# Respreading the prologue's bank work (score maxima, value projection, output bias) and moving the ACT-issued key-stack DMAs to the sync queue

A Trainium2 kernel in raw Bass, reviewed for correctness before it was run.

## The reference

~~~python
import numpy as np
import jax
import jax.numpy as jnp
def _softmax(x, axis=-1):
    return jax.nn.softmax(x, axis=axis)
def _gelu(x):
    return jax.nn.gelu(x, approximate=True)
def _silu(x):
    return jax.nn.silu(x)
def _sigmoid(x):
    return jax.nn.sigmoid(x)
def _layernorm(x, axis=-1, eps=1e-05):
    m = jnp.mean(x, axis=axis, keepdims=True)
    v = jnp.var(x, axis=axis, keepdims=True)
    return (x - m) / jnp.sqrt(v + eps)
def _scatter_add(tgt, idx, src, axis=0):
    return tgt.at[idx].add(src)
def _segment_sum(src, seg, n):
    return jax.ops.segment_sum(src, seg, n)
kernel_name = 'mk_conv_seq_d2_conv_nchw512_r2_c2f2f8'
def setup_inputs(seed: int=0):
    np.random.seed(seed)
    _w = jnp.asarray
    def _rec_inputs():
        import jax
        import jax.numpy as jnp
        _gk = jax.random.key(seed)
        x = -0.0002928 + 1 * jax.random.normal(jax.random.fold_in(_gk, 1), (8, 256, 32, 32), jnp.float32)
        return x
    x = _rec_inputs()
    def _L0_conv_setup():
        import jax, jax.numpy as jnp
        import numpy as np
        NUM_HEADS = 8
        NUM_GROUPS = 32
        EPS = 1e-05
        key = jax.random.key(seed)
        ks = jax.random.split(key, 7)
        B, C, Hs, Ws = (8, 256, 32, 32)
        x = jax.random.normal(ks[0], (B, C, Hs, Ws), jnp.float32)
        gn_w = 1.0 + 0.02 * jax.random.normal(ks[1], (C,), jnp.float32)
        gn_b = 0.02 * jax.random.normal(ks[2], (C,), jnp.float32)
        qkv_w = 0.02 * jax.random.normal(ks[3], (3 * C, C), jnp.float32)
        qkv_b = 0.02 * jax.random.normal(ks[4], (3 * C,), jnp.float32)
        proj_w = 0.02 * jax.random.normal(ks[5], (C, C), jnp.float32)
        proj_b = 0.02 * jax.random.normal(ks[6], (C,), jnp.float32)
        return {'x': x, 'gn_w': gn_w, 'gn_b': gn_b, 'qkv_w': qkv_w, 'qkv_b': qkv_b, 'proj_w': proj_w, 'proj_b': proj_b}
    _L0_conv_all = _L0_conv_setup()
    _L0_conv_in = {k: v for k, v in _L0_conv_all.items() if k in ('gn_w', 'gn_b', 'qkv_w', 'qkv_b', 'proj_w', 'proj_b')}
    del _L0_conv_all
    def _L1_conv_setup():
        import jax, jax.numpy as jnp
        import numpy as np
        key = jax.random.key(seed)
        k1, k2, k3, k4, k5 = jax.random.split(key, 5)
        B, C, H, W = (4, 256, 32, 32)
        Cq = C // 8
        x = jax.random.normal(k1, (B, C, H, W), dtype=jnp.float32)
        Wq = jax.random.normal(k2, (Cq, C), dtype=jnp.float32) * (1.0 / np.sqrt(C))
        Wk = jax.random.normal(k3, (Cq, C), dtype=jnp.float32) * (1.0 / np.sqrt(C))
        Wv = jax.random.normal(k4, (C, C), dtype=jnp.float32) * (1.0 / np.sqrt(C))
        gamma = jax.random.normal(k5, (1,), dtype=jnp.float32) * 0.1
        return {'x': x, 'Wq': Wq, 'Wk': Wk, 'Wv': Wv, 'gamma': gamma}
    _L1_conv_all = _L1_conv_setup()
    _L1_conv_in = {k: v for k, v in _L1_conv_all.items() if k in ('Wq', 'Wk', 'Wv', 'gamma')}
    del _L1_conv_all
    return {'x': x, 'L0_conv_gn_w': _L0_conv_in['gn_w'], 'L0_conv_gn_b': _L0_conv_in['gn_b'], 'L0_conv_qkv_w': _L0_conv_in['qkv_w'], 'L0_conv_qkv_b': _L0_conv_in['qkv_b'], 'L0_conv_proj_w': _L0_conv_in['proj_w'], 'L0_conv_proj_b': _L0_conv_in['proj_b'], 'L1_conv_Wq': _L1_conv_in['Wq'], 'L1_conv_Wk': _L1_conv_in['Wk'], 'L1_conv_Wv': _L1_conv_in['Wv'], 'L1_conv_gamma': _L1_conv_in['gamma']}
def reference(x, L0_conv_gn_w, L0_conv_gn_b, L0_conv_qkv_w, L0_conv_qkv_b, L0_conv_proj_w, L0_conv_proj_b, L1_conv_Wq, L1_conv_Wk, L1_conv_Wv, L1_conv_gamma):
    import jax
    import jax.numpy as jnp
    def _L0_conv_ref(x, gn_w, gn_b, qkv_w, qkv_b, proj_w, proj_b):
        import jax, jax.numpy as jnp
        import numpy as np
        NUM_HEADS = 8
        NUM_GROUPS = 32
        EPS = 1e-05
        B, C = (x.shape[0], x.shape[1])
        T = int(np.prod(x.shape[2:]))
        xr = x.reshape(B, C, T)
        g = xr.reshape(B, NUM_GROUPS, -1)
        mu = g.mean(axis=-1, keepdims=True)
        var = g.var(axis=-1, keepdims=True)
        h = ((g - mu) * jax.lax.rsqrt(var + EPS)).reshape(B, C, T)
        h = h * gn_w[:, None] + gn_b[:, None]
        qkv = jnp.einsum('oc,bct->bot', qkv_w, h) + qkv_b[:, None]
        ch = C // NUM_HEADS
        qkv = qkv.reshape(B * NUM_HEADS, 3 * ch, T)
        q, k, v = (qkv[:, :ch], qkv[:, ch:2 * ch], qkv[:, 2 * ch:])
        scale = 1.0 / jnp.sqrt(jnp.sqrt(jnp.asarray(ch, q.dtype)))
        w = jnp.einsum('bct,bcs->bts', q * scale, k * scale)
        w = jax.nn.softmax(w.astype(jnp.float32), axis=-1).astype(q.dtype)
        a = jnp.einsum('bts,bcs->bct', w, v).reshape(B, C, T)
        out = jnp.einsum('oc,bct->bot', proj_w, a) + proj_b[:, None]
        return (xr + out).reshape(x.shape)
    def _L1_conv_ref(x, Wq, Wk, Wv, gamma):
        import jax, jax.numpy as jnp
        import numpy as np
        b, c, h, w = x.shape
        n = h * w
        xf = x.reshape(b, c, n)
        q = jnp.einsum('oc,bcn->bno', Wq, xf)
        k = jnp.einsum('oc,bcn->bon', Wk, xf)
        v = jnp.einsum('oc,bcn->bon', Wv, xf)
        energy = jnp.einsum('bno,bom->bnm', q, k)
        attn = jax.nn.softmax(energy, axis=-1)
        out = jnp.einsum('bcj,bij->bci', v, attn)
        out = out.reshape(b, c, h, w)
        return gamma.reshape(()) * out + x
    def _gn(v, G=32, eps=1e-05):
        B_, C_, H_, W_ = v.shape
        g = v.reshape(B_, G, C_ // G, H_, W_)
        m = jnp.mean(g, axis=(2, 3, 4), keepdims=True)
        s = jnp.var(g, axis=(2, 3, 4), keepdims=True)
        return ((g - m) / jnp.sqrt(s + eps)).reshape(v.shape)
    def _ln_c(v, eps=1e-06):
        m = jnp.mean(v, axis=1, keepdims=True)
        s = jnp.var(v, axis=1, keepdims=True)
        return (v - m) / jnp.sqrt(s + eps)
    def _ln_t(v, eps=1e-05):
        m = jnp.mean(v, axis=-1, keepdims=True)
        s = jnp.var(v, axis=-1, keepdims=True)
        return (v - m) / jnp.sqrt(s + eps)
    def _to_tokens(v):
        B_, C_, H_, W_ = v.shape
        return v.reshape(B_, C_, H_ * W_).transpose(0, 2, 1)
    def _from_tokens(t, like):
        B_, C_, H_, W_ = like.shape
        return t.transpose(0, 2, 1).reshape(B_, C_, H_, W_)
    x = _L0_conv_ref(x, L0_conv_gn_w, L0_conv_gn_b, L0_conv_qkv_w, L0_conv_qkv_b, L0_conv_proj_w, L0_conv_proj_b)
    x = _L1_conv_ref(x, L1_conv_Wq, L1_conv_Wk, L1_conv_Wv, L1_conv_gamma)
    return x
_drawn_inputs = setup_inputs
def setup_inputs(seed=0):
    import zlib
    import numpy as np
    out = dict(_drawn_inputs(seed))
    spreads = {}
    factors = {'L0_conv_gn_w': 8.0,
     'L0_conv_gn_b': 8.0,
     'L0_conv_qkv_w': 8.0,
     'L0_conv_qkv_b': 8.0,
     'L0_conv_proj_w': 7.49,
     'L0_conv_proj_b': 49.869}
    for name, (base, spread) in spreads.items():
        noise = np.random.default_rng([zlib.crc32(name.encode()), seed]).standard_normal(out[name].shape)
        drawn = base * np.exp(spread * noise) if base else spread * noise
        out[name] = jnp.asarray(drawn.astype(out[name].dtype))
    for name, factor in factors.items():
        out[name] = (out[name] * factor).astype(out[name].dtype)
    return out
~~~

## The kernel before

This version passed the check below.

Parts that the change does not touch are left out, as marked.

~~~python
from contextlib import ExitStack
import concourse.bass as bass
from concourse import mybir
F32 = mybir.dt.float32
F32R = mybir.dt.float32r
I32 = mybir.dt.int32
ACT = mybir.ActivationFunctionType
ALU = mybir.AluOpType
AX = mybir.AxisListType
P = 128
B, C, T = 8, 256, 1024
KT = C // P
HEADS, CH = 8, 32
GROUPS = 2
GH = HEADS // GROUPS
HALF = T // 2
SB = T // P
QUARTER = T // 4
EPS = 1e-5
NEWTON = 3
SCALE = float(CH) ** -0.25
HI_HI_LO = 3 * CH
ROWS = HI_HI_LO + 2
L0_UNITS, L1_UNITS = 64, 8
SLOTS = L0_UNITS + L1_UNITS
STACK_DMAS = 6 * GH
PRING = 6
L1_AT = 48
PIECES, PIECES1 = 4, 2
PIECE = HALF // PIECES
def spread(plan, start, end, entries):
    for i, e in enumerate(entries):
        plan[start + i * (end - start) // len(entries)].append(e)
def max_entries(g, c):
    return [("M", g, c, j, tb, h) for j in range(GH) for tb in range(4) for h in range(2)] + [("MC", g, c), ("T", g, c)]
def plan_of(kind):
    plan = [[] for _ in range(SLOTS)]
    before, after = kind != "first", kind in ("first", "steady")
    chunk = {(g, c): max_entries(g, c) for g in range(GROUPS) for c in range(2)}
    maxima1 = [("M1", tb, h) for tb in range(SB) for h in range(2)] + [("MC1",), ("T1",)]
    qk = [[("QK", t, g, n) if n < 2 else ("HL", t, g) for t in range(2) for n in range(3)] for g in range(GROUPS)]
    early = 16
    def sums(g, c, at):
        plan[at].append(("SUM", g, c))
        for p in range(PIECES):
            plan[at + 1 + p].append(("R", g, c, p))
    def sums1():
        for c in range(4):
            at = L1_AT + 4 + 2 * c
            plan[at].append(("SUM1", c))
            for p in range(PIECES1):
                plan[at + 1 + p].append(("R1", c, p))
    if kind == "prologue":
        plan[0] = [("BN", 0), ("BN", 1), ("AGG",), ("G1",), ("G2",), ("NORM",), ("H", 0), ("H", 1)]
        plan[1] = qk[0]
        plan[2] = [e for e in qk[1] if e[0] == "QK"] + [("VT", 0, q) for q in range(2)] + [("PB",)]
        plan[3] = chunk[0, 0]
        plan[4] = [("HL", 0, 1), ("HL", 1, 1)] + chunk[0, 1][:early]
        return plan
    if kind != "first":
        plan[0] += [("A", 3, 0), ("A", 3, 1)]
    if kind == "epilogue":
        plan[2] += [("P", m, 0) for m in range(KT)] + [("QK1", 0), ("VT1", 0), ("VT1", 1)]
        sums(1, 1, 3)
        plan[8] += [("P", m, 1) for m in range(KT)] + [("QK1", 1), ("VT1", 2), ("VT1", 3)] + maxima1
        sums1()
        return plan
    if before:
        sums(1, 1, 2)
        spread(plan, 7, 13, [("P", m, n) for n in range(2) for m in range(KT)] + [("QK1", n) for n in range(2)])
        spread(plan, 28, 29, [("VT1", 0)])
        spread(plan, 33, 47, [("VT1", q) for q in range(1, 4)])
    spread(plan, 3, 7, [("VT", 1, q) for q in range(2)])
    if after:
        for at, e in ((10, ("BN", 0)), (12, ("BN", 1)), (14, ("AGG",)), (15, ("G1",)), (16, ("G2",)), (17, ("NORM",)),
                      (19, ("H", 0)), (20, ("H", 1))):
            plan[at].append(e)
        spread(plan, 24, 36, [e for e in qk[0] if e[0] == "QK"])
        spread(plan, 34, 38, [("HL", t, 0) for t in range(2)])
        spread(plan, 58, 64, qk[1][:3])
        spread(plan, 64, 70, qk[1][3:])
        spread(plan, 42, 43, [("VT", 0, 0)])
        spread(plan, 57, 58, [("VT", 0, 1)])
    for ci, n in enumerate((14, 30, 46)):
        for pair in range(2):
            plan[n + 1 + pair].append(("A", ci, pair))
    sums(0, 0, 18)
    sums(0, 1, 35)
    sums(1, 0, 50)
    if before:
        sums1()
    spread(plan, 0, 9, chunk[0, 1][early:])
    spread(plan, 9, 27, chunk[1, 0])
    if before:
        spread(plan, 21, 43, maxima1)
    spread(plan, 27, 46, chunk[1, 1])
    if after:
        spread(plan, 46, 62, chunk[0, 0])
        spread(plan, 63, 72, chunk[0, 1][:early])
    return plan
NO_BANK = ("MC", "MC1", "BN", "AGG", "NORM", "H", "HL", "A", "R", "R1")
SCALAR_USES = ("QK", "VT", "VT1", "SUM", "SUM1")
def attention(nc, x, qkv_wT, qkv_b, gn_w, gn_b, proj_wT, proj_b, wqT, wkT, wvT, gamma, ident_in, gavg_in, out):
    x_v = x.rearrange("b (k p) t -> b p k t", p=P)
    out_v = out.rearrange("b (k p) t -> b p k t", p=P)
    kinds = ("prologue", "first", "steady", "last", "epilogue")
    plans = {k: plan_of(k) for k in kinds}
    banks = {k: [e for slot in plans[k] for e in slot if e[0] not in NO_BANK] for k in kinds}
    place = {k: {e: i for i, e in enumerate(banks[k])} for k in kinds}
    users = {"w": lambda e: True, "a": lambda e: e[0] in SCALAR_USES, "d": lambda e: e[0] not in SCALAR_USES}
    size = {u: {k: sum(map(of, banks[k])) for k in kinds} for u, of in users.items()}
    turn = {k: {e: sum(map(users["a" if e[0] in SCALAR_USES else "d"], banks[k][:i + 1]))
                for i, e in enumerate(banks[k])} for k in kinds}
    def w_base(kind, b, user="w"):
        n = size[user]
        if kind == "prologue":
            return 0
        if kind == "first":
            return n["prologue"]
        steady = n["prologue"] + n["first"] - n["steady"]
        if kind == "epilogue":
            return steady + n["steady"] * (B - 1) + n["last"]
        return n["steady"] * b + steady
    with ExitStack() as ctx:
        def sb(name, shape, dt=F32):
            return ctx.enter_context(nc.sbuf_tensor(name, shape, dt))
        def sem(name):
            return ctx.enter_context(nc.semaphore(name))
        wqkv = sb("wqkv", [P, KT, 3 * C])
        wproj = sb("wproj", [P, KT, C])
        wqk1 = sb("wqk1", [P, KT, 2 * CH])
        wv1 = sb("wv1", [P, KT, C])
        qkvb = sb("qkvb", [P, 3 * KT])
        qkbs = sb("qkbs", [P, 4])
        gnw = sb("gnw", [P, KT])
        gnb = sb("gnb", [P, KT])
        projb = sb("projb", [P, KT])
        outb = sb("outb", [P, KT])
        gam = sb("gam", [P, 1])
        ident = sb("ident", [P, P])
        gavg = sb("gavg", [P, P])
        ones = sb("ones", [P, P])
        xa = sb("xa", [P, KT, T])
        h = sb("h", [P, KT, T])
        y = sb("y", [P, KT, T])
        part_hi = sb("part_hi", [P, 2, T], F32R)
        part_lo = sb("part_lo", [P, 2, T])
        qs = [sb(f"qs{g}", [P, GH, T], F32R) for g in range(GROUPS)]
        ks = [sb(f"ks{g}", [P, GH, T], F32R) for g in range(GROUPS)]
        qs1 = sb("l1_qs", [P, T], F32R)
        ks1 = sb("l1_ks", [P, T], F32R)
        vt = sb("vt", [P, SB, C])
        vt1 = sb("l1_vt", [P, SB, C])
        probs = sb("probs", [P, PRING, T])
        acc = sb("acc", [P, 2, 2, T])
        attn = sb("attn", [P, KT, T])
        raw1 = sb("raw1", [P, 4, KT, QUARTER])
        rec = sb("rec", [P, HALF])
        rec1 = sb("rec1", [P, 2, QUARTER])
        acc1 = acc[:, 1, 0, :]
        bst = sb("bst", [P, KT, 2, 6])
        mv = sb("mv", [P, KT, 2])
        mu = sb("mu", [P, KT])
        dev = sb("dev", [P, KT])
        dev2 = sb("dev2", [P, KT])
        vpd = sb("vpd", [P, KT])
        rstd = sb("rstd", [P, KT])
        var = sb("var", [P, KT])
        half = sb("half", [P, KT], I32)
        aff_a = sb("aff_a", [P, KT])
        mua = sb("mua", [P, KT])
        aff_b = sb("aff_b", [P, KT])
        carry = sb("carry", [P, 1])
        mpart = sb("mpart", [P, 16, 2])
        mcol = sb("mcol", [P, 16])
        mpart1 = sb("mpart_l1", [P, SB, 2])
        mcol1 = sb("mcol_l1", [P, SB])
        mrow = [[sb(f"mrow{g}{c}", [16, 2, P], F32R) for c in range(2)] for g in range(GROUPS)]
        mrow1 = sb("mrow1", [SB, 2, P], F32R)
        st = ctx.enter_context(nc.psum_tensor("st", [P, 2, T], F32))
        work = ctx.enter_context(nc.psum_tensor("work", [P, 3, HALF], F32))
        pv = ctx.enter_context(nc.psum_tensor("pv", [P, HALF], F32))
# ... lines 183 to 192 left out
        s_wa = sem("s_wa")
        s_part = sem("s_part")
        s_scaled = sem("s_scaled")
        s_hi = sem("s_hi")
        s_hi1 = sem("s_hi1")
        s_stack = [sem(f"s_stack{g}") for g in range(GROUPS)]
# ... lines 199 to 213 left out
        s_copy1 = sem("s_copy1")
        s_add0 = sem("s_add0")
        s_addv = sem("s_addv")
        s_add1 = sem("s_add1")
        s_rec = sem("s_rec")
        s_norm = sem("s_norm")
        s_done1 = sem("s_done1")
        s_rec1 = sem("s_rec1")
        s_sc1 = sem("s_sc1")
        s_out = [sem(f"s_out{c}") for c in range(4)]
        ADDS0 = 12 * 4
        ADDS1 = 3 * 4
        L1_CHUNK = L1_AT // 16
        def wait_used(eng, e, kind, b):
            if e[0] in SCALAR_USES:
                eng.wait_ge(s_wa, w_base(kind, b, "a") + turn[kind][e])
            else:
                eng.wait_ge(s_wd, w_base(kind, b, "d") + turn[kind][e])
        def unit_use(n):
            if L1_AT <= n < L1_AT + L1_UNITS:
                return 1, n - L1_AT
            return 0, (n if n < L1_AT else n - L1_UNITS)
        def wait_unit_done(eng, sem0, sem1, n, b):
            layer, i = unit_use(n)
            if layer:
                eng.wait_ge(sem1, L1_UNITS * (b - 1) + i + 1)
            else:
                eng.wait_ge(sem0, L0_UNITS * b + i + 1)
        def wait_added(eng, i, b):
            ci, blk, pair = i // 16, i % 16 // 2, i % 2
            if blk == SB - 1:
                eng.wait_ge(s_addv, 8 * b + 2 * ci + pair + 1)
            else:
                eng.wait_ge(s_add0, ADDS0 * b + 12 * ci + 2 * (max(blk, 1) - 1) + pair + 1)
        def last_slot(ci):
            return 16 * ci + 15 + (L1_UNITS if ci >= L1_CHUNK else 0)
        def slots_of(kind):
            if kind == "prologue":
                return []
            if kind == "epilogue":
                return list(range(L1_AT, L1_AT + L1_UNITS))
            return [n for n in range(SLOTS) if kind != "first" or not L1_AT <= n < L1_AT + L1_UNITS]
        def stack_rows(eng, g, t, rows=(0, 1, 2), done=None):
            stack = (qs, ks)[t][g]
            hi, lo = part_hi[:, t, :].bitcast(F32), part_lo[:, t, :]
            for r in rows:
                src = ((hi, hi, lo) if t == 0 else (hi, lo, hi))[r]
                for j in range(GH):
                    eng.dma_start(stack[CH * r:CH * (r + 1), j, :].bitcast(F32),
                                  src[CH * j:CH * (j + 1), :]).then_inc(done or s_stack[g], 16)
        def run_steps(eng, step):
            step("prologue", -1)
            step("first", 0)
            with eng.Fori(1, B - 1) as b:
                step("steady", b)
            step("last", B - 1)
            step("epilogue", B)
        block = ctx.enter_context(nc.Block())
        @block.sync
        def _(sp):
            for k in range(KT):
                sp.dma_start(xa[:, k, :], x_v[0, :, k, :]).then_inc(s_x, 16)
            for dst, src in ((gavg[:, :], gavg_in), (gnw[:, :], gn_w), (gnb[:, :], gn_b), (qkvb[:, :], qkv_b)):
                sp.dma_start(dst, src).then_inc(s_norm_const, 16)
            for dst, src in ((wqkv[:, :, :], qkv_wT.rearrange("(k p) o -> p k o", p=P)),
                             (ident[:, :], ident_in),
                             (wproj[:, :, :], proj_wT.rearrange("(k p) o -> p k o", p=P)),
                             (wqk1[:, :, 0:CH], wqT.rearrange("(k p) o -> p k o", p=P)),
                             (wqk1[:, :, CH:2 * CH], wkT.rearrange("(k p) o -> p k o", p=P)),
                             (wv1[:, :, :], wvT.rearrange("(k p) o -> p k o", p=P)),
                             (projb[:, :], proj_b), (gam[:, :], gamma)):
                sp.dma_start(dst, src).then_inc(s_const, 16)
            for c in range(4):
                sp.sem_inc(s_out[c], 16)
            def max_rows(g, c, kind, b):
                wait_used(sp, ("T", g, c), kind, b)
                for part in range(2):
                    r = HI_HI_LO + part
                    for j in range(GH):
                        dst = qs[g][r:r + 1, j, c * HALF:(c + 1) * HALF].bitcast(F32).rearrange("o (t x) -> o t x", x=P)
                        sp.dma_start(dst, mrow[g][c][4 * j:4 * j + 4, part, :].bitcast(F32)).then_inc(s_mrow[g][c], 16)
            def step(kind, b):
                if kind == "prologue":
                    sp.wait_ge(s_hi, 1)
                    stack_rows(sp, 0, 0, (0,))
                    sp.wait_ge(s_part, 1)
                    stack_rows(sp, 0, 0, (2,))
                    max_rows(0, 0, kind, b)
                    return
                if kind != "epilogue":
                    sp.wait_ge(s_wd, w_base(kind, b, "d"))
                    sp.wait_ge(s_part, 4 * b + 4)
                    for t in range(2):
                        stack_rows(sp, 1, t)
                if kind in ("first", "steady"):
                    sp.wait_ge(s_h, KT * (b + 1))
                    for k in range(KT):
                        sp.dma_start(xa[:, k, :], x_v[b + 1, :, k, :]).then_inc(s_x, 16)
                if kind == "first":
                    sp.dma_start(y[:, :, :], x_v[0]).then_inc(s_y, 16)
                if kind != "epilogue":
                    max_rows(0, 1, kind, b)
                if kind == "epilogue" or kind == "last" or kind == "steady":
                    wait_used(sp, ("QK1", 1), kind, b)
                    hi, lo = h[:, 0, :], h[:, 1, :]
                    for stack, p0, rows in ((qs1, 0, (hi, hi, lo)), (ks1, CH, (hi, lo, hi))):
                        for r, src in enumerate(rows):
                            sp.dma_start(stack[CH * r:CH * (r + 1), :].bitcast(F32), src[p0:p0 + CH, :]).then_inc(s_stack1, 16)
                if kind != "epilogue":
                    max_rows(1, 0, kind, b)
                if kind in ("first", "steady"):
                    sp.wait_ge(s_part, 4 * b + 6)
                    for t in range(2):
                        stack_rows(sp, 0, t)
                if kind != "first":
                    wait_used(sp, ("T1",), kind, b)
                    for part in range(2):
                        r = HI_HI_LO + part
                        dst = qs1[r:r + 1, :].bitcast(F32).rearrange("o (t x) -> o t x", x=P)
                        sp.dma_start(dst, mrow1[:, part, :].bitcast(F32)).then_inc(s_mrow1, 16)
                if kind != "epilogue":
                    max_rows(1, 1, kind, b)
                if kind != "first":
                    for c in range(4):
                        sp.wait_ge(s_done1, 4 * PIECES1 * (b - 1) + PIECES1 * (c + 1))
                        sp.dma_start(out_v[b - 1, :, :, c * QUARTER:(c + 1) * QUARTER],
                                     raw1[:, c, :, :]).then_inc(s_out[c], 16)
                if kind in ("steady", "last"):
                    sp.dma_start(y[:, :, :], x_v[b]).then_inc(s_y, 16)
                if kind in ("first", "steady"):
                    max_rows(0, 0, kind, b)
            run_steps(sp, step)
            for c in range(4):
                sp.wait_ge(s_out[c], 16 * (B + 1))
        @block.tensor
        def _(pe):
            mm = nc.tensor.matmul
            def scores_by_key(n, kind, b):
                layer, i = unit_use(n)
                if kind == "epilogue" and n < L1_AT + 2:
                    pe.wait_ge(s_exp0, L0_UNITS * B)
                elif n >= 2:
                    before = n - 2
                    if kind == "first" and L1_AT <= before < L1_AT + L1_UNITS:
                        before -= L1_UNITS
                    wait_unit_done(pe, s_exp0, s_exp1, before, b)
                elif kind != "first":
                    pe.wait_ge(s_exp0, L0_UNITS * b - 1 + n)
                if layer:
                    c, part = i // 2, i % 2
                    if i == 0:
                        pe.wait_ge(s_mrow1, 32 * b)
                    for q in range(4):
                        s0 = (4 * part + q) * P
                        last = mm(st[:, n % 2, q * QUARTER:(q + 1) * QUARTER], ks1[0:ROWS, s0:s0 + P],
                                  qs1[0:ROWS, c * QUARTER:(c + 1) * QUARTER], start=True, stop=True)
                    last.then_inc(s_st1, 1)
                    return
                g, c, blk, pair = i // 32, i // 16 % 2, i % 16 // 2, i % 2
                if i % 16 == 0:
                    pe.wait_ge(s_mrow[g][c], 128 * b + 128)
                for j in (2 * pair, 2 * pair + 1):
                    last = mm(st[:, n % 2, (j % 2) * HALF:(j % 2 + 1) * HALF], ks[g][0:ROWS, j, blk * P:(blk + 1) * P],
                              qs[g][0:ROWS, j, c * HALF:(c + 1) * HALF], start=True, stop=True)
                last.then_inc(s_st0, 1)
            def product_l0(n, b):
                _, i = unit_use(n)
                g, blk = i // 32, i % 16 // 2
                wait_unit_done(pe, s_exp0, s_exp1, n, b)
                for j in range(GH):
                    last = mm(pv[CH * j:CH * (j + 1), :], vt[:, blk, g * P + CH * j:g * P + CH * (j + 1)],
                              probs[:, (n - 1 + j // 2) % PRING, (j % 2) * HALF:(j % 2 + 1) * HALF],
                              start=(blk == 0), stop=(blk == SB - 1), tile_position=(0, CH * j))
                last.then_inc(s_pv0, 1)
            def pv_free(ci, kind, b):
# ... lines 389 to 409 left out
            def fill_bank(e, kind, b):
# ... lines 411 to 462 left out
                elif what == "VT1":
                    for s in range(2):
                        blk = 2 * e[1] + s
                        for k in range(KT):
                            last = mm(bank[:, s * C:(s + 1) * C], y[:, k, blk * P:(blk + 1) * P], wv1[:, k, :],
                                      start=(k == 0), stop=(k == KT - 1))
                elif what == "PB":
                    for m in range(KT):
                        for k in range(KT):
# ... lines 472 to 478 left out
                elif what == "G2":
                    wait_used(pe, ("G1",), kind, b)
                    last = mm(bank[:, 0:KT], gavg[:, :], vpd[:, :], start=True, stop=True)
                elif what == "QK":
                    _, t, g, n = e
                    if (t, g, n) == (0, 0, 0):
# ... lines 485 to 489 left out
                    for k in range(KT):
                        last = mm(bank, wqkv[:, k, col:col + P], h[:, k, n * HALF:(n + 1) * HALF],
                                  start=(k == 0), stop=(k == KT - 1))
                elif what == "VT":
                    _, g, q = e
                    for s in range(4):
# ... lines 496 to 500 left out
            def step(kind, b):
                units = slots_of(kind)
                for n, entries in enumerate(plans[kind]):
# ... lines 504 to 515 left out
                    elif n % 2 and n - 3 in units and unit_use(n - 2)[0] == 0:
                        ci = unit_use(n - 2)[1] // 16
                        if unit_use(n - 2)[1] % 16 == 1:
                            pv_free(ci, kind, b)
                            if ci == 2:
                                wait_used(pe, ("VT", 1, 1), kind, b)
                            elif ci == 0 and kind == "first":
                                wait_used(pe, ("VT", 0, 1), "prologue", b - 1)
                        product_l0(n - 2, b)
            run_steps(pe, step)
        @block.scalar
        def _(act):
            def exponentials(n, kind, b):
                layer, i = unit_use(n)
                if layer:
                    act.wait_ge(s_st1, L1_UNITS * (b - 1) + i + 1)
                else:
                    act.wait_ge(s_st0, L0_UNITS * b + i + 1)
                prev = n - PRING
                if kind == "first" and L1_AT <= prev < L1_AT + L1_UNITS:
                    prev -= -(-(prev - L1_AT + 1) // PRING) * PRING
                if kind == "epilogue" and n < L1_AT + PRING:
                    act.wait_ge(s_pv0, 32 * B)
                    act.wait_ge(s_addv, 8 * B)
                elif prev >= 0:
                    pl, pi = unit_use(prev)
                    if pl:
                        act.wait_ge(s_pv1, L1_UNITS * (b - 1) + pi + 1)
                        act.wait_ge(s_add1, ADDS1 * (b - 1) + 3 * (pi // 2) + 1)
                    else:
                        act.wait_ge(s_pv0, 32 * b + pi // 2 + 1)
                        wait_added(act, pi, b)
                elif kind != "first":
                    act.wait_ge(s_pv0, 32 * b + 1 + prev // 2)
                    wait_added(act, L0_UNITS + prev, b - 1)
                nc.scalar.activation(probs[:, n % PRING, :], st[:, n % 2, :], ACT.Exp).then_inc(s_exp1 if layer else s_exp0, 1)
            def use_bank(e, kind, b):
                i = place[kind][e]
                bank = work[:, i % 3, :]
                if e[0] == "QK" and e[3] == 0:
                    if kind == "prologue" and e == ("QK", 0, 0, 0):
                        act.wait_ge(s_scaled, 1)
                    if e[2] == 1 and kind == "prologue":
                        pass
                    elif e[1] == 0 and e[2] == 1:
                        act.wait_ge(s_stack[0], 16 * STACK_DMAS * (b + 2))
                    elif e[1] == 0 and kind != "prologue":
                        act.wait_ge(s_stack[1], 16 * STACK_DMAS * (b + 1))
                elif e == ("VT", 1, 0) and kind != "first":
                    act.wait_ge(s_pv0, 32 * b)
                elif e[0] == "SUM":
                    n = (4 * (b - 1) if e[1:] == (1, 1) else 4 * b) + 2 * e[1] + e[2]
                    if kind != "first" or e[1:] != (0, 0):
                        act.wait_ge(s_norm, PIECES * n)
                elif e[0] == "SUM1":
                    if e[1] >= 2:
                        act.wait_ge(s_done1, PIECES1 * (4 * (b - 1) + e[1] - 1))
                act.wait_ge(s_w, w_base(kind, b) + i + 1)
                if e[0] == "SUM":
                    last = nc.scalar.copy(rec[:, :], bank)
                elif e[0] == "SUM1":
                    last = nc.scalar.copy(rec1[:, e[1] % 2, :], bank[:, 0:QUARTER])
                elif e[0] == "QK":
                    _, t, g, n = e
                    dst = attn if kind == "prologue" and g == 1 else part_lo
                    last = nc.scalar.activation(dst[:, t, n * HALF:(n + 1) * HALF], bank, ACT.Identity,
                                                bias=qkbs[:, 2 * t + g:2 * t + g + 1], scale=SCALE)
                elif e[0] == "VT":
                    _, g, q = e
                    last = nc.scalar.copy(vt[:, 4 * q:4 * q + 4, g * P:(g + 1) * P], bank.rearrange("p (s c) -> p s c", s=4))
                else:
                    last = nc.scalar.copy(vt1[:, 2 * e[1]:2 * e[1] + 2, :], bank.rearrange("p (s c) -> p s c", s=2))
                last.then_inc(s_wa, 1)
            def step(kind, b):
                units = slots_of(kind)
                for n, entries in enumerate(plans[kind]):
                    if n in units:
                        exponentials(n, kind, b)
                    for e in entries:
                        if e[0] in SCALAR_USES:
                            use_bank(e, kind, b)
                        elif e[0] == "H":
                            act.wait_ge(s_stats, 6 * (b + 2))
                            if e[1] == 0 and kind != "prologue":
                                act.wait_ge(s_w, w_base(kind, b) + place[kind][("VT", 1, 1)] + 1)
                                if kind != "first":
                                    act.wait_ge(s_stack1, 96 * b)
                            nc.scalar.activation(h[:, e[1], :], xa[:, e[1], :], ACT.Identity, bias=aff_b[:, e[1]:e[1] + 1],
                                                 scale=aff_a[:, e[1]:e[1] + 1]).then_inc(s_h, 1)
                    if kind == "prologue":
                        if n == 1:
                            act.wait_ge(s_hi, 2)
                            stack_rows(act, 0, 1, (0,))
                            act.wait_ge(s_part, 2)
                            stack_rows(act, 0, 1, (1,))
                        continue
                    if L1_AT + 2 <= n < L1_AT + 2 + L1_UNITS and n % 2 and n - 2 in units:
                        c = (n - L1_AT - 3) // 2
                        act.wait_ge(s_pv1, L1_UNITS * (b - 1) + 2 * c + 2)
                        act.wait_ge(s_out[c], 16 * b)
                        nc.scalar.copy(raw1[:, c, :, :], pv[:, :].rearrange("p (m t) -> p m t", m=KT)).then_inc(s_copy1, 1)
                    ci = 3 if n == 1 and kind != "first" else {last_slot(c) + 2: c for c in range(3)}.get(n, -1)
                    if ci >= 0 and (kind != "epilogue" or ci == 3):
                        bb = b - 1 if ci == 3 else b
                        act.wait_ge(s_pv0, 32 * bb + 8 * (ci + 1))
                        if ci == 0 and kind != "first":
                            act.wait_ge(s_w, w_base(kind, b) + place[kind][("P", KT - 1, 1)] + 1)
                        nc.scalar.copy(attn[:, ci // 2, (ci % 2) * HALF:(ci % 2 + 1) * HALF], pv[:, :]).then_inc(s_copy0, 1)
            run_steps(act, step)
        @block.gpsimd
        def _(pool):
            pool.memset(ones[:, :], 1.0).then_inc(s_ones, 1)
            for i, rows in enumerate((ks[0][HI_HI_LO:ROWS, :, :], ks[1][HI_HI_LO:ROWS, :, :], ks1[HI_HI_LO:ROWS, :])):
                pool.wait_ge(s_ones, i + 1)
                pool.memset(rows.bitcast(F32), 1.0).then_inc(s_ones, 1)
            def step(kind, b):
                if kind == "prologue":
                    for t, r in ((0, 1), (1, 2)):
                        pool.wait_ge(s_hi, t + 1)
                        stack_rows(pool, 0, t, (r,), s_soft)
                    pool.wait_ge(s_soft, 16 * 2 * GH)
                    pool.sem_inc(s_stack[0], 16 * 2 * GH)
                    return
                base = w_base(kind, b)
                for n in slots_of(kind):
                    layer, i = unit_use(n)
                    if layer:
                        c = i // 2
                        if i % 2 == 0:
                            continue
                        pool.wait_ge(s_exp1, L1_UNITS * (b - 1) + i + 1)
                        if c:
                            pool.wait_ge(s_w, base + place[kind][("SUM1", c - 1)] + 1)
                        a0 = ADDS1 * (b - 1) + 3 * c
                        pool.tensor_tensor(acc1, probs[:, (n - 1) % PRING, :], probs[:, n % PRING, :],
                                           ALU.add).then_inc(s_add1, 1)
                        pool.wait_ge(s_add1, a0 + 1)
                        pool.tensor_tensor(acc1[:, 0:HALF], acc1[:, 0:HALF], acc1[:, HALF:T], ALU.add).then_inc(s_add1, 1)
                        pool.wait_ge(s_add1, a0 + 2)
                        pool.tensor_tensor(acc1[:, 0:QUARTER], acc1[:, 0:QUARTER], acc1[:, QUARTER:HALF],
                                           ALU.add).then_inc(s_add1, 1)
                        continue
                    ci, blk, pair = i // 16, i % 16 // 2, i % 2
                    if blk in (0, SB - 1):
                        continue
                    pool.wait_ge(s_exp0, L0_UNITS * b + i + 1)
                    if blk == 1 and pair == 0:
                        if ci == 0 and kind != "first":
                            pool.wait_ge(s_w, base)
                        elif ci == 1 and kind != "first":
                            pool.wait_ge(s_w, base + place[kind][("SUM", 1, 1)] + 1)
                        elif ci == 3 and kind != "first":
                            pool.wait_ge(s_w, base + place[kind][("SUM1", 3)] + 1)
                        elif ci >= 2:
                            pool.wait_ge(s_w, base + place[kind][("SUM", 0, ci - 2)] + 1)
                    a = acc[:, ci % 2, pair, :]
                    if blk > 1:
                        wait_added(pool, i - 2, b)
                    first = probs[:, (n - 2) % PRING, :] if blk == 1 else a
                    pool.tensor_tensor(a, first, probs[:, n % PRING, :], ALU.add).then_inc(s_add0, 1)
            run_steps(pool, step)
        @block.vector
        def _(dve):
            def use_bank(e, kind, b):
                base = w_base(kind, b)
                i = place[kind][e]
                if e[0] == "M" and e[3:] == (0, 0, 0):
                    g, c = e[1:3]
                    if g == c == 0 and kind != "prologue":
                        dve.wait_ge(s_mc[1][1], b + 1)
                    elif (g, c) == (0, 1):
                        dve.wait_ge(s_mc[0][0], b + 2)
                    elif g:
                        dve.wait_ge(s_mc[g - 1 + c][1 - c], b + 1)
                dve.wait_ge(s_w, base + i + 1)
                bank = work[:, i % 3, :]
                what = e[0]
                if what == "M":
                    _, g, c, j, tb, half = e
                    last = dve.reduce_max(mpart[:, 4 * j + tb, half:half + 1], bank, AX.X)
                elif what == "M1":
                    _, tb, half = e
# ... lines 698 to 717 left out
                elif what == "QK1":
# ... lines 719 to 723 left out
                    last = dve.tensor_tensor(h[0:2 * CH, 1, n * HALF:(n + 1) * HALF].bitcast(F32R), src, hi, ALU.subtract)
                elif what == "PB":
                    dve.wait_ge(s_const, 16 * 8)
                    last = dve.tensor_tensor(outb[:, :], bank[:, 0:KT], projb[:, :], ALU.add)
# ... lines 728 to 761 left out
            def own_step(e, kind, b):
                if e[0] == "HL":
                    _, t, g = e
                    k = 4 * (b + 1) + 2 * g + t
                    wait_used(dve, ("QK", t, g, 1), kind, b)
                    if g == 0 and kind != "prologue":
                        dve.wait_ge(s_st0, L0_UNITS * b + 32)
                    src = part_lo
                    if kind == "prologue" and g == 1:
                        src = attn
                        dve.wait_ge(s_stack[0], 16 * STACK_DMAS)
                    dve.tensor_copy(part_hi[:, t, :], src[:, t, :]).then_inc(s_hi, 1)
                    dve.wait_ge(s_hi, k + 1)
                    dve.tensor_tensor(part_lo[:, t, :].bitcast(F32R), src[:, t, :], part_hi[:, t, :].bitcast(F32),
                                      ALU.subtract).then_inc(s_part, 1)
                elif e[0] == "R":
                    _, g, c, p = e
# ... lines 779 to 845 left out
def kernel(x, L0_conv_gn_w, L0_conv_gn_b, L0_conv_qkv_w, L0_conv_qkv_b, L0_conv_proj_w, L0_conv_proj_b,
# ... lines 847 to 873 left out
    args = [nc.dram_tensor(f"in_{k}", a.shape, mybir.dt.from_np(a.dtype), kind="ExternalInput").ap()
            for k, a in arrays.items()]
    out = nc.dram_tensor("out_0", (B, C, T), F32, kind="ExternalOutput").ap()
# ... lines 877 to 880 left out
~~~

## The change

The prologue's first chunk of score maxima is spread over slots 3 to 10, interleaved with the value projections and the output-bias product, so the scalar and vector engines drain the three work banks in parallel. Only half of the early maxima of chunk (0, 1) stay in the prologue; the "first" step takes the other half in its opening slots, so the first exponentials can start sooner. The key-stack copies that the scalar queue issued in the prologue move to the sync queue, which leaves ACT free for projections.

~~~diff
--- before.py
+++ after.py
@@ -52,11 +52,12 @@
                 plan[at + 1 + p].append(("R1", c, p))
     if kind == "prologue":
         plan[0] = [("BN", 0), ("BN", 1), ("AGG",), ("G1",), ("G2",), ("NORM",), ("H", 0), ("H", 1)]
         plan[1] = qk[0]
-        plan[2] = [e for e in qk[1] if e[0] == "QK"] + [("VT", 0, q) for q in range(2)] + [("PB",)]
-        plan[3] = chunk[0, 0]
-        plan[4] = [("HL", 0, 1), ("HL", 1, 1)] + chunk[0, 1][:early]
+        plan[2] = [e for e in qk[1] if e[0] == "QK"]
+        spread(plan, 3, 11, chunk[0, 0])
+        spread(plan, 4, 10, [("VT", 0, q) for q in range(2)] + [("PB",)])
+        plan[11] = [("HL", 0, 1), ("HL", 1, 1)] + chunk[0, 1][:early // 2]
         return plan
     if kind != "first":
         plan[0] += [("A", 3, 0), ("A", 3, 1)]
     if kind == "epilogue":
@@ -90,8 +91,10 @@
     if before:
         sums1()
     spread(plan, 0, 9, chunk[0, 1][early:])
     spread(plan, 9, 27, chunk[1, 0])
+    if kind == "first":
+        spread(plan, 0, 4, chunk[0, 1][early // 2:early])
     if before:
         spread(plan, 21, 43, maxima1)
     spread(plan, 27, 46, chunk[1, 1])
     if after:
@@ -297,8 +300,12 @@
                     sp.wait_ge(s_hi, 1)
                     stack_rows(sp, 0, 0, (0,))
                     sp.wait_ge(s_part, 1)
                     stack_rows(sp, 0, 0, (2,))
+                    sp.wait_ge(s_hi, 2)
+                    stack_rows(sp, 0, 1, (0,))
+                    sp.wait_ge(s_part, 2)
+                    stack_rows(sp, 0, 1, (1,))
                     max_rows(0, 0, kind, b)
                     return
                 if kind != "epilogue":
                     sp.wait_ge(s_wd, w_base(kind, b, "d"))
@@ -602,13 +609,8 @@
                                     act.wait_ge(s_stack1, 96 * b)
                             nc.scalar.activation(h[:, e[1], :], xa[:, e[1], :], ACT.Identity, bias=aff_b[:, e[1]:e[1] + 1],
                                                  scale=aff_a[:, e[1]:e[1] + 1]).then_inc(s_h, 1)
                     if kind == "prologue":
-                        if n == 1:
-                            act.wait_ge(s_hi, 2)
-                            stack_rows(act, 0, 1, (0,))
-                            act.wait_ge(s_part, 2)
-                            stack_rows(act, 0, 1, (1,))
                         continue
                     if L1_AT + 2 <= n < L1_AT + 2 + L1_UNITS and n % 2 and n - 2 in units:
                         c = (n - L1_AT - 3) // 2
                         act.wait_ge(s_pv1, L1_UNITS * (b - 1) + 2 * c + 2)
~~~

## The check

The check is the build for the chip, then a run in the instruction-level simulator with its race detector on. The run must end, and the outputs must be finite and agree with the reference within bounds. The ways it can end:

A. it passes
B. a data race: two accesses to the same memory (SBUF, PSUM or DRAM) that nothing orders, a PSUM bank conflict among them
C. a semaphore race: a wait that different increments can meet, or an increment or clear that is not ordered with a wait and can change what the wait sees
D. deadlock or hang: instructions wait on each other for ever, whether the build finds the cycle, the simulator stops, or the run times out
E. NaN or inf turns up in an output or on the way
F. wrong values: finite, but they differ from the reference by more than the check allows
G. a read of memory that was never written or still holds another tile's data, or an access out of bounds
H. the build refuses the kernel: no space, an operand or instruction that the hardware rules do not allow, or a check of the builder such as low-precision accumulation
I. the chip stops the program with an error

## The review, before the run

**Stack DMAs moved from ACT to SP.** `s_stack[0]` still receives 16 DMAs from SP (four `stack_rows` calls of `GH` = 4). Pool still adds `sem_inc(s_stack[0], 16 * 2 * GH)`. That makes 24 × 16 = `16 * STACK_DMAS`. Each new call waits on its producer (`s_hi` 2, `s_part` 2), and HL(0,0) and HL(1,0) in slot 1 depend on nothing SP issues later. The prologue's HL for group 1 still waits on `s_stack[0]` before overwriting `part_hi` and `part_lo`. Safe.

**ACT without its old waits.** QK of group 1 goes to `attn` in the prologue, so ACT touches neither `part_lo` nor the stacks early. Safe.

**Prologue order.** `chunk[0, 0]` has 34 entries over slots 3 to 10, with MC and T in slot 10. VT, VT and PB land in slots 4, 6 and 8. PB, whose DVE use waits for all eight constants, still precedes the T that needs `ident`. `max_rows(0, 0)` uses `turn`, which is rebuilt from the plan. M of (0,1) waits on `s_mc[0][0]` ≥ 1, which MC(0,0) supplies. Safe on the visible lines.

**Bases.** The prologue now has 2 + 8 + 2 + 1 + 33 + 8 = 54 bank entries, down from 62. "first" has 8 more, 157. `w_base` uses the sum of both from "steady" onward, so later bases do not move.

**The "first" plan, the least trusted place.** `first` already has `after` true, so `spread(plan, 63, 72, chunk[0, 1][:early])` puts all 16 early maxima in its tail, for the next batch. The new line `spread(plan, 0, 4, chunk[0, 1][early // 2:early])` puts entries 8 to 15 in its head as well, for the current batch. These are the same tuples, `("M", 0, 1, 1, tb, h)`. Nothing in an entry says which batch it serves.

The lookup is `place = {k: {e: i for i, e in enumerate(banks[k])} for k in kinds}`. A repeated key keeps only its last index, and `turn` behaves the same way. Before the change no plan held an entry twice, so this was sound.

Numbers for "first":
- Slot 0 is M16, M17, M8, M9 of chunk (0,1), because the `early:` spread is appended first. M8 is really bank entry 2.
- Its second copy sits in slot 67. Only M9 to M15 of the bank entries follow it, so `place` gives 157 − 8 = 149.
- DVE runs `i = place[kind][e]` and then `dve.wait_ge(s_w, base + i + 1)`, that is `s_w` ≥ 54 + 150 = 204. PE has completed only about 56 fills at that point.

PE cannot run ahead to 204. There are three work banks, and refilling one needs its drain, counted in `s_wd` or `s_wa`. DVE is parked on M8 and drains nothing more. The body of `fill_bank` is not shown, but it takes the same `(e, kind, b)`. If it uses `place` too, PE itself stops at M8, waiting for the drain of an entry near 146.

Both readings end with PE and DVE waiting on each other. SP then never sees T(0,1), and ACT runs out of scores.

**Could something else fail earlier?** The stall comes in the first slot of "first", before any output store. A PE write to the wrong bank (149 % 3 = 2, the same as 2 % 3) would not collide for M8 in any case. No shape, dtype or allocation changes, so the build has no new operand to refuse. Order of maxima within `mpart` is harmless, since MC stays in slot 8, after all of them.

Chances: A 2%, B 2%, C 1%, D 92%, E 0.5%, F 1%, G 0.5%, H 0.5%, I 0.5%.

Forecast: D

## The result

The version deadlocked.

~~~text
DeadlockException: Deadlock detected!
simulate(): machine quiescent with 61 timeline(s) still parked — deadlock:
  core 0 I-130: parked on SemWait { wait: SyncWait { sync_type: semaphore, id: 109, ant_name: Some("s_wd"), wait_mode: sem_ge_imm, wait_value: Some(69), wait_reg: None }, receive_overhead_ns: 0 }
  core 0 I-3875: parked on SemWait { wait: SyncWait { sync_type: semaphore, id: 134, ant_name: Some("s_st0"), wait_mode: sem_ge_imm, wait_value: Some(2), wait_reg: None }, receive_overhead_ns: 8 }
  core 0 I-3877: parked on DeviceAcquire { device: Engine { engine: Activation, component: WAIT_STAGE }, role: OTHER, parts: DeviceParts { mask: 65535, mode: 0 } }
  core 0 I-3879: parked on DeviceAcquire { device: Engine { engine: Activation, component: WAIT_STAGE }, role: OTHER, parts: DeviceParts { mask: 65535, mode: 0 } }
  core 0 I-3881: parked on DeviceAcquire { device: Engine { engine: Activation, component: WAIT_STAGE }, role: OTHER, parts: DeviceParts { mask: 65535, mode: 0 } }
  core 0 I-3883: parked on DeviceAcquire { device: Engine { engine: Activation, component: WAIT_STAGE }, role: OTHER, parts: DeviceParts { mask: 65535, mode: 0 } }
  core 0 I-3885: parked on DeviceAcquire { device: Engine { engine: Activation, component: WAIT_STAGE }, role: OTHER, parts: DeviceParts { mask: 65535, mode: 0 } }
  core 0 I-3887: parked on DeviceAcquire { device: Engine { engine: Activation, component: WAIT_STAGE }, role: OTHER, parts: DeviceParts { mask: 65535, mode: 0 } }
  core 0 I-3890: parked on DeviceAcquire { device: Engine { engine: Activation, component: WAIT_STAGE }, role: OTHER, parts: DeviceParts { mask: 65535, mode: 0 } }
  core 0 I-5407: parked on SemWait { wait: SyncWait { sync_type: semaphore, id: 136, ant_name: Some("s_exp0"), wait_mode: sem_ge_imm, wait_value: Some(3), wait_reg: None }, receive_overhead_ns: 35 }
  core 0 I-5409: parked on DeviceAcquire { device: Engine { engine: Pool, component: WAIT_STAGE }, role: OTHER, parts: DeviceParts { mask: 65535, mode: 0 } }
  core 0 I-5411: parked on DeviceAcquire { device: Engine { engine: Pool, component: WAIT_STAGE }, role: OTHER, parts: DeviceParts { mask: 65535, mode: 0 } }
  core 0 I-614: parked on DeviceAcquire { device: Engine { engine: PE, component: WAIT_STAGE }, role: OTHER, parts: DeviceParts { mask: 65535, mode: 0 } }
  core 0 I-614: parked on SemWait { wait: SyncWait { sync_type: semaphore, id: 110, ant_name: Some("s_wa"), wait_mode: sem_ge_imm, wait_value: Some(25), wait_reg: None }, receive_overhead_ns: 29 }
[cut]
~~~

## The repair

A later version passed the same check. Against the failing version:

~~~diff
--- before.py
+++ after.py
@@ -50,19 +50,19 @@
             plan[at].append(("SUM1", c))
             for p in range(PIECES1):
                 plan[at + 1 + p].append(("R1", c, p))
     if kind == "prologue":
         plan[0] = [("BN", 0), ("BN", 1), ("AGG",), ("G1",), ("G2",), ("NORM",), ("H", 0), ("H", 1)]
         plan[1] = qk[0]
         plan[2] = [e for e in qk[1] if e[0] == "QK"]
         spread(plan, 3, 11, chunk[0, 0])
         spread(plan, 4, 10, [("VT", 0, q) for q in range(2)] + [("PB",)])
-        plan[11] = [("HL", 0, 1), ("HL", 1, 1)] + chunk[0, 1][:early // 2]
+        plan[11] = [("HL", 0, 1), ("HL", 1, 1)] + chunk[0, 1][:early]
         return plan
     if kind != "first":
         plan[0] += [("A", 3, 0), ("A", 3, 1)]
     if kind == "epilogue":
         plan[2] += [("P", m, 0) for m in range(KT)] + [("QK1", 0), ("VT1", 0), ("VT1", 1)]
         sums(1, 1, 3)
         plan[8] += [("P", m, 1) for m in range(KT)] + [("QK1", 1), ("VT1", 2), ("VT1", 3)] + maxima1
         sums1()
         return plan
@@ -86,20 +86,18 @@
         for pair in range(2):
             plan[n + 1 + pair].append(("A", ci, pair))
     sums(0, 0, 18)
     sums(0, 1, 35)
     sums(1, 0, 50)
     if before:
         sums1()
     spread(plan, 0, 9, chunk[0, 1][early:])
     spread(plan, 9, 27, chunk[1, 0])
-    if kind == "first":
-        spread(plan, 0, 4, chunk[0, 1][early // 2:early])
     if before:
         spread(plan, 21, 43, maxima1)
     spread(plan, 27, 46, chunk[1, 1])
     if after:
         spread(plan, 46, 62, chunk[0, 0])
         spread(plan, 63, 72, chunk[0, 1][:early])
     return plan
 NO_BANK = ("MC", "MC1", "BN", "AGG", "NORM", "H", "HL", "A", "R", "R1")
 SCALAR_USES = ("QK", "VT", "VT1", "SUM", "SUM1")
~~~

## Which parts matter

Each of these was run through the same check:

- only the part of the repair at lines 59 to 59 (from `plan[11] = [("HL", 0, 1), ("HL", 1, 1)] + chunk[0, 1][:early // 2]`) of the failing version: deadlocked, as before
- only the part of the repair at lines 95 to 96 (from `if kind == "first":`) of the failing version: produced NaN or inf ("NonfiniteError: dt.float32@st_set:[[2048, 128], [1, 1024]]_acted has 111 nonfinite elements, 0.084686279296875%")

## Why

**The fault.** `spread(plan, 0, 4, chunk[0, 1][early // 2:early])` puts M8 to M15 of chunk (0,1) into the head of the "first" plan. Its tail already holds them through `spread(plan, 63, 72, chunk[0, 1][:early])`, for the next batch. The tuples are equal, and `place = {k: {e: i for i, e in enumerate(banks[k])} for k in kinds}` keeps only the last index of a repeated key. `turn` is built the same way.

**The numbers.**
- The prologue has 54 bank entries, 10 of them scalar uses.
- "first" has 157 bank entries, 15 of them scalar uses.
- Slot 0 of "first" is M16, M17, M8, M9, so M8's true index is 2.
- The tail copy of M8 is in slot 67 with seven bank entries after it, so `place` returns 149.
- Slot 66 holds QK(1,1,1), M6, M7, which makes index 146 QK(1,1,1).

`work` has three banks, so index 149 reuses the bank of index 146. QK(1,1,1) is the fifteenth and last scalar use of "first", and 10 + 15 = 25. That is PE's parked wait, `s_wa` 25. `fill_bank` is left out, but this exact match indicates that it takes M8's index from `place` and waits for the drain of the entry three before.

**Order of the waits.**
- In PE's code, M8 in slot 0 comes before the fill of QK(1,1,1) in slot 66. PE waits for ACT to drain a bank that PE itself fills later, so it never gets there.
- In ACT's code, the exponential of slot 1 comes before its use of QK(1,1,1). It is parked on `s_st0` 2, the second score, which PE has not issued.
- Pool's first add in "first" needs the third exponential, hence `s_exp0` 3.
- SP is at `max_rows(0, 1)`. The prologue gives 44 vector uses; T(0,1) follows 16 proper maxima and 8 duplicates, so its turn is 25, and 44 + 25 = 69, its parked `s_wd` value.
- DVE should stand at M8 on `s_w` ≥ 54 + 150 = 204. Its line is not in the printed part of the list.

**The repair.** The run of parts separates its two pieces.
- Removing the `if kind == "first":` spread ends the deadlock. Restoring `[:early]` in the prologue alone still deadlocked, because the duplicates remained.
- Removing the spread alone leaves M8 to M15 of batch 0 in neither plan, and the run gave 111 nonfinite elements. Those entries are head j = 1 of chunk (0,1). `mpart` is shared by the chunks, so its columns 4 to 7 would keep the maxima of chunk (0,0), and a maximum that is too small lets `Exp` overflow. That path is inferred; the tool names only the activated `st`.
- `plan[11] = ... chunk[0, 1][:early]` puts the eight maxima back.

Both pieces are needed, and together they cure the fault: each key is unique in its plan again and every maximum is computed. The repair gives up moving the eight maxima into "first". One way to keep that move would be entries that name their batch (not run).

The respread of the prologue and the stack DMAs moved to SP stay in the passing version, so they are not the cause.

**Not settled:** the body of `fill_bank`, the DVE line, and the rest of the 61 parked timelines.

## On a chip

It would hang on a chip too: the wait values are fixed in the instruction streams, and PE waits for a count that only its own later work can bring about. The Trainium skill, page "Debugging Trainium Hangs", lists an unsatisfiable set of semaphore waits as a cause of kernel hangs and describes how such a run ends in an execution timeout. No chip run is shown.

## The review in hindsight

The forecast was right. The deciding step was to ask what the new tuples were and where else the same plan held them: "A repeated key keeps only its last index". Working that through to index 149 and `s_w` ≥ 204 turned a suspicion about scheduling into a wait that cannot be met. The prediction that SP would stop before T(0,1) and ACT would run out of scores matches the printed waits on `s_wd` 69 and `s_st0` 2.

One sentence is loose: "Both readings end with PE and DVE waiting on each other." PE is parked on `s_wa`, which ACT raises, so DVE is not what holds it. The review stopped at "an entry near 146". Counting slot 66 as QK(1,1,1), M6, M7 names entry 146 as a scalar use and gives `s_wa` 25. It also shows that PE blocks on its own later fill, whatever DVE does.

## What to carry to other kernels

When a schedule looks up positions in a dict keyed by work items, check after every change to the plan that no item occurs twice in one plan. A comprehension keeps the last index silently, and a wait that an earlier copy derives from it then points to the wrong place. When work moves between steps, also count that each item still runs once for every batch: here removing the duplicate without restoring its twin traded the deadlock for nonfinite values.
